# A change to a kernel

A Trainium2 kernel in raw Bass. Each change is traced through the code before it is run; then its result is given, and at the end why.

## The inputs

The reference program's inputs, by name, type and shape:

~~~text
L0_attn_x: float32 [8, 512, 256]
L0_attn_w_gate: float32 [256, 4]
L0_attn_w_q: float32 [256, 128]
L0_attn_w_k: float32 [4, 256, 128]
L0_attn_w_v: float32 [4, 256, 256]
L0_attn_w_gk1: float32 [4, 256, 16]
L0_attn_w_gk2: float32 [4, 16, 128]
L0_attn_b_gk: float32 [4, 128]
L0_attn_w_ks: float32 [256, 128]
L0_attn_w_vs: float32 [256, 256]
L0_attn_w_gk1s: float32 [256, 16]
L0_attn_w_gk2s: float32 [16, 128]
L0_attn_b_gks: float32 [128]
L0_attn_w_g: float32 [256, 256]
L0_attn_w_o: float32 [256, 256]
L0_attn_norm_w: float32 [64]
L0_ffn_Ws: float32 [256, 8]
L0_ffn_bs: float32 [8]
L0_ffn_W1: float32 [8, 256, 1024]
L0_ffn_b1: float32 [8, 1024]
L0_ffn_W2: float32 [8, 1024, 256]
L0_ffn_b2: float32 [8, 256]
~~~

## The kernel

This version passes the check below. Parts that the changes do not touch are left out, as marked.

~~~python
from contextlib import ExitStack
import concourse.bass as bass
from concourse import mybir
F32 = mybir.dt.float32
F32R = mybir.dt.float32r
BF16 = mybir.dt.bfloat16
I32 = mybir.dt.int32
U32 = mybir.dt.uint32
I8 = mybir.dt.int8
ALU = mybir.AluOpType
ACT = mybir.ActivationFunctionType
AX = mybir.AxisListType.X
NB, S0, D = 8, 512, 256
NT = NB * S0
NM, NH = 4, 4
CAP = 256
EPS = 1e-5
RW = 468
WQ, WG, WK, WV, WO, WN = 0, 212, 468, 1108, 2388, 2644
NE, FF = 8, 1024
OZ = NM * CAP
QSCALE = 32.0 ** -0.5
class Lane:
    def __init__(self, eng, sem):
        self.eng, self.sem, self.n, self.seen = eng, sem, 0, {}
    def wait(self, *tokens):
        for t in tokens:
            if t is not None and self.seen.get(t[0].name, 0) < t[1]:
                self.eng.wait_ge(t[0], t[1])
                self.seen[t[0].name] = t[1]
    def mark(self, ins):
        self.n += 1
        ins.then_inc(self.sem, 1)
        return self.sem, self.n
class Chan:
    def __init__(self, sem):
        self.sem, self.n = sem, 0
    def mark(self, ins):
        self.n += 16
        ins.then_inc(self.sem, 16)
        return self.sem, self.n
ORDER = "xgbkdpt"
def build(nc: bass.Bass, x, w_gate, w_q, w_k, w_v, w_gk1, w_gk2, b_gk, w_ks, w_vs, w_gk1s, w_gk2s, b_gks,
          w_g, w_o, norm_w, Ws, bs, W1, b1, W2, b2, out, lim32=1280.0, lim64=2048.0):
    with ExitStack() as ctx:
        scope = [ctx]
        def sb(name, shape, dt=F32):
            return scope[-1].enter_context(nc.sbuf_tensor(name, shape, dt))
        def sem(name):
            return ctx.enter_context(nc.semaphore(name))
        PE = Lane(nc.tensor, sem("s_pe"))
        V = Lane(nc.vector, sem("s_v"))
        A = Lane(nc.scalar, sem("s_a"))
        G = Lane(nc.gpsimd, sem("s_g"))
        SP = Lane(nc.sync, sem("s_sp"))
        pe, v, a, g, sp = nc.tensor, nc.vector, nc.scalar, nc.gpsimd, nc.sync
        rows_d = [nc.dram_tensor(f"rows_d{b}", (S0 + 1, RW), F32, kind="Internal").ap() for b in range(NB)]
        o_d = [nc.dram_tensor(f"o_d{b}", (OZ + 1, D), F32, kind="Internal").ap() for b in range(NB)]
        xn2_d = nc.dram_tensor("xn2_d", (NT, D + NE), F32, kind="Internal").ap()
        out_f = out.rearrange("b s d -> (b s) d")
        TX, TQ, KZ, VB, AB, OB, UT, PF = [
            ctx.enter_context(nc.psum_tensor(n, [128, 512], F32))
            for n in ("TX", "TQ", "KZ", "VB", "AB", "OB", "UT", "PF")]
        ident = sb("ident", [128, 128])
        Pr = sb("Pr", [128, NE, 32])
        krow = sb("krow", [128, 8, 3])
        prow = sb("prow", [128, 8, 3])
        sgn = sb("sgn", [128, 3])
        cthr = sb("cthr", [128, 3])
        blk1 = sb("blk1", [128, 128], BF16)
        blkS = sb("blkS", [128, 128], BF16)
        triS = sb("triS", [128, 128], BF16)
        difM = sb("difM", [128, 128], BF16)
        ic128 = sb("ic128", [128, 128], BF16)
        slot = sb("slot", [128, 32])
        n128 = sb("n128", [128, 32])
        gcol = sb("gcol", [128, 1])
        b1c = sb("b1c", [128, NE, 8])
        scope.append(ctx.enter_context(ExitStack()))
        epsc = sb("epsc", [128, 1])
        zrow = sb("zrow", [1, RW])
        sufU = sb("sufU", [128, 128], BF16)
        ones_b = sb("ones_b", [128, 128], BF16)
        ones_f = sb("ones_f", [128, 128])
        iota_s = sb("iota_s", [128, CAP], BF16)
        idv = sb("idv", [128, 2, 4], BF16)
        ltm = sb("ltm", [128, 4, 4, 4])
        scm = sb("scm", [128, 256])
        rsm = sb("rsm", [128, 16])
        moff = sb("moff", [128, 16])
        amask = sb("amask", [128, 4, 4, 32], I8)
        bdm = sb("bdm", [128, 4, 64])
        wh = sb("wh", [128, 2, WN], F32R)
        wl = sb("wl", [128, 2, WN], F32R)
        w2 = sb("w2", [128, 5, 128])
# ... lines 96 to 98 left out
        c_w = [Chan(sem(f"c_w{i}")) for i in range(8)]
        c_x = [Chan(sem(f"c_x{i}")) for i in range(3)]
        c_r = [Chan(sem(f"c_r{i}")) for i in range(2)]
        c_z = Chan(sem("c_z"))
        a.preload_act_table_set("natural_log_exp_and_others")
        tk = {}
        t0 = G.mark(g.memset(ident[:, :], 0.0))
        tk["eps"] = G.mark(g.memset(epsc[:, :], EPS))
        t1 = G.mark(g.memset(ones_b[:, :], 1.0))
        t2 = G.mark(g.memset(ones_f[:, :], 1.0))
        t3 = G.mark(g.memset(zrow[:, :], 0.0))
        t4 = G.mark(g.memset(w2[:, :, :], 0.0))
        tk["w2z"] = t4
        t5 = G.mark(g.memset(amask[:, :, :, :], 1))
        t6 = G.mark(g.memset(ltm[:, :, :, :], 1.0))
        t7 = G.mark(g.memset(scm[:, :], 1.0))
        t8 = G.mark(g.memset(rsm[:, :], 1.0))
        t8 = G.mark(g.memset(blk1[:, :], 1.0))
        t8 = G.mark(g.memset(difM[:, :], 0.0))
        t8 = G.mark(g.memset(gcol[:, :], 256.0))
        g.memset(sgn[:, 0:2], 1.0)
        g.memset(sgn[:, 2:3], -1.0)
        g.memset(cthr[:, 0:2], 512.0)
        g.memset(cthr[:, 2:3], -3072.0)
        for r in range(8):
            step = float(1 << (14 if r == 0 else 14 - 2 * r))
            for c in range(3):
                k = c + 1 if r else 1
                g.memset(krow[:, r, c:c + 1], step * (1 if c < 2 else -1))
                t8 = G.mark(g.memset(prow[:, r, c:c + 1], (k * step - 0.5) * (1 if c < 2 else -1)))
        G.wait(t8)
        g.affine_select(out=ident[:, :], in_=ident[:, :], compare_op=ALU.not_equal, fill=1.0, base=0,
                        pattern=[[-1, 128]], channel_multiplier=1)
        G.wait(t8)
        g.affine_select(out=sufU[:, :], in_=ones_b[:, :], compare_op=ALU.is_ge, fill=0.0, base=0,
                        pattern=[[-1, 128]], channel_multiplier=1)
        g.affine_select(out=amask[:, :, :, :], in_=amask[:, :, :, :], compare_op=ALU.is_ge, fill=0.0, base=0,
                        pattern=[[32, 4], [0, 4], [1, 32]], channel_multiplier=-1)
        t9 = G.mark(g.affine_select(out=bdm[:, :, :], in_=ones_f[:, :].rearrange("p (a c) -> p a c", a=2)[:, 0:1, :].to_broadcast([128, 4, 64]),
                                    compare_op=ALU.is_ge, fill=0.0, base=0,
                                    pattern=[[-32, 4], [0, 64]], channel_multiplier=1))
        v3 = "p (a c) -> p a c"
        t10 = G.mark(g.affine_select(out=blk1[:, :].rearrange(v3, c=16), in_=blk1[:, :].rearrange(v3, c=16), compare_op=ALU.is_ge,
                                     fill=0.0, base=0, pattern=[[-16, 8], [0, 16]], channel_multiplier=1))
        G.wait(t9, t10)
        t10 = G.mark(g.affine_select(out=blk1[:, :].rearrange(v3, c=16), in_=blk1[:, :].rearrange(v3, c=16), compare_op=ALU.is_ge,
                                     fill=0.0, base=15, pattern=[[16, 8], [0, 16]], channel_multiplier=-1))
        g.affine_select(out=triS[:, :], in_=ones_b[:, :], compare_op=ALU.is_gt, fill=0.0, base=0,
                        pattern=[[1, 128]], channel_multiplier=-1)
        t11 = G.mark(g.affine_select(out=difM[:, :], in_=difM[:, :], compare_op=ALU.not_equal, fill=1.0, base=0,
                                     pattern=[[-1, 128]], channel_multiplier=1))
        G.wait(t10, t11)
        g.affine_select(out=blkS[:, :], in_=blk1[:, :], compare_op=ALU.is_gt, fill=0.0, base=0,
                        pattern=[[1, 128]], channel_multiplier=-1)
        g.affine_select(out=difM[:, :], in_=difM[:, :], compare_op=ALU.not_equal, fill=-1.0, base=1,
                        pattern=[[-1, 128]], channel_multiplier=1)
        g.iota(ic128[:, :], pattern=[[1, 128]], base=0, channel_multiplier=0, allow_small_or_imprecise_dtypes=True)
        g.iota(slot[:, :], pattern=[[128, 32]], base=0, channel_multiplier=1, allow_small_or_imprecise_dtypes=True)
        g.iota(n128[:, :], pattern=[[-128, 32]], base=0, channel_multiplier=0, allow_small_or_imprecise_dtypes=True)
        for e in range(NE):
            t12 = G.mark(g.affine_select(out=gcol[:, :], in_=gcol[:, :], compare_op=ALU.not_equal,
                                         fill=0.0 if e == 0 else 256.0 - 4096.0, base=-16 * e, pattern=[[0, 1]],
                                         channel_multiplier=1))
            G.wait(t12)
        g.affine_select(out=bdm[:, :, :], in_=bdm[:, :, :], compare_op=ALU.is_ge, fill=0.0, base=31,
                        pattern=[[32, 4], [0, 64]], channel_multiplier=-1)
        g.affine_select(out=ltm[:, :, :, :], in_=ltm[:, :, :, :], compare_op=ALU.is_gt, fill=0.0, base=0,
                        pattern=[[0, 4], [1, 4], [-1, 4]], channel_multiplier=0)
        g.affine_select(out=scm[:, :], in_=scm[:, :], compare_op=ALU.is_gt, fill=0.0, base=0,
                        pattern=[[0, 2], [1, 128]], channel_multiplier=0)
        g.affine_select(out=rsm[:, :], in_=rsm[:, :], compare_op=ALU.is_gt, fill=0.0, base=0,
                        pattern=[[0, 4], [1, 4]], channel_multiplier=0)
        g.iota(iota_s[:, :], pattern=[[1, CAP]], base=0, channel_multiplier=0, allow_small_or_imprecise_dtypes=True)
        g.iota(idv[:, 0, :], pattern=[[0, 4]], base=0, channel_multiplier=1, allow_small_or_imprecise_dtypes=True)
        g.iota(idv[:, 1, :], pattern=[[128, 4]], base=-S0, channel_multiplier=0, allow_small_or_imprecise_dtypes=True)
        tk["const"] = G.mark(g.iota(moff[:, :], pattern=[[0, 4], [CAP, 4]], base=0, channel_multiplier=0,
                                    allow_small_or_imprecise_dtypes=True))
        tk["ident"] = tk["const"]
        SP.wait(t3)
        for b in range(NB):
            c_z.mark(sp.dma_start(rows_d[b][S0:S0 + 1, :], zrow[:, :]))
            tk["z"] = c_z.mark(sp.dma_start(o_d[b][OZ:OZ + 1, :], zrow[:, 0:D]))
        xs = [sb(f"xs{i}", [128, 4, D]) for i in range(3)]
        rows = sb("rows", [128, 4, RW])
        xTh = sb("xTh", [128, 2, 512], F32R)
# ... lines 184 to 209 left out
        idx = [sb(f"idx{i}", [128, 8], U32) for i in range(2)]
        XG = [sb(f"XG{i}", [128, 2, RW]) for i in range(2)]
# ... lines 212 to 214 left out
        hT = sb("hT", [128, 256])
# ... lines 216 to 224 left out
        qb = [sb(f"qb{i}", [128, 2, 4, 4, 32]) for i in range(2)]
        qh = [sb(f"qh{i}", [128, 2, 128]) for i in range(2)]
        vs = [sb(f"vs{i}", [128, 2, 256]) for i in range(2)]
        At = [sb(f"At{i}", [128, 4, 4, 32]) for i in range(2)]
# ... lines 229 to 238 left out
        c_o = [Chan(sem(f"c_o{i}")) for i in range(2)]
        free = {k: [] for k in ("TX", "TQ", "KZ", "VB", "OB", "UT")}
        free["AB"] = [V.mark(v.memset(AB[:, :], 0.0))]
        for i in range(2):
            G.mark(g.memset(At[i][:, :, :, :], 0.0))
            G.mark(g.memset(qb[i][:, :, :, :, :], 0.0))
        tmz = G.mark(g.memset(hT[:, :], 0.0))
        G.wait(tmz)
        tmz = G.mark(g.affine_select(out=hT[:, :], in_=hT[:, :], compare_op=ALU.not_equal, fill=-1.0, base=-16,
                                     pattern=[[0, 256]], channel_multiplier=1))
        scope.append(ctx.enter_context(ExitStack()))
        wraw = sb("wraw", [128, 2, WN])
        raw = wraw[:, :, :]
        b1r = sb("b1r", [64, 128])
        def load_x(b):
            while b >= 3 and ("xs_free", b) not in tk:
                yield "held"
            SP.wait(*tk.get(("xs_free", b), []))
            tk["x", b] = c_x[b % 3].mark(sp.dma_start(xs[b % 3][:, :, :], x[b].rearrange("(j p) d -> p j d", p=128)))
            yield
# ... lines 259 to 265 left out
        a.dma_start(raw[:, :, 208:212], w_gate.rearrange(kt, p=128)).then_inc(c_w[0].sem, 16)
        sp.dma_start(raw[:, :, 212:468], w_g.rearrange(kt, p=128)).then_inc(c_w[0].sem, 16)
        tk["wA"] = (c_w[0].sem, 16 * 6)
        sp.dma_start(raw[:, :, WK + 512:WK + 640], w_ks.rearrange(kt, p=128)).then_inc(c_w[1].sem, 16)
        sp.dma_start(raw[:, :, WV + 1024:WV + 1280], w_vs.rearrange(kt, p=128)).then_inc(c_w[1].sem, 16)
        tk["wS"] = (c_w[1].sem, 32)
        for k in range(2):
# ... lines 273 to 282 left out
        tk["w2"] = (c_w[3].sem, 64)
# ... lines 284 to 290 left out
        tk["ws"] = (c_w[5].sem, 32)
        def split(name, c0, c1, eng_hi, eng_lo, *after):
            eng_hi.wait(*after)
            if eng_hi is A:
                th = A.mark(a.activation(wh[:, :, c0:c1], raw[:, :, c0:c1], ACT.Copy))
            else:
                th = eng_hi.mark(eng_hi.eng.tensor_copy(wh[:, :, c0:c1], raw[:, :, c0:c1]))
            eng_lo.wait(th, *after)
            tk[name] = eng_lo.mark(eng_lo.eng.tensor_tensor(wl[:, :, c0:c1], raw[:, :, c0:c1],
                                                            wh[:, :, c0:c1].bitcast(F32), ALU.subtract))
# ... lines 301 to 305 left out
        def take(bank):
            while held[bank]:
                yield "held"
            held[bank] = True
        def give(bank, *tokens):
            free[bank], held[bank] = list(tokens), False
        def need(*keys):
            while any(k not in tk for k in keys):
                yield "held"
        def past(depth, name, i):
            return [(name, i)] if i >= depth else []
        def run_all(gen):
            for _ in gen:
                pass
        def proj(b):
# ... lines 321 to 387 left out
                tk["sg", b, jj] = G.mark(g.tensor_tensor(sg[s3][:, 2 * jj:2 * jj + 2, :], gcl[:, :, :], sgt[:, :, :], ALU.mult))
                tk["gcl_free",] = [tk["sg", b, jj]]
                yield
            SP.wait(tk["rows", b, 3], *tk.get(("rows_free", b), []))
            tk["rowsd", b] = c_r[b % 2].mark(sp.dma_start(
                rows_d[b][0:S0, :].rearrange("(j p) d -> p j d", p=128), rows[:, :, :]))
        def route(b):
            s2, s3 = b % 2, b % 3
            L = rows[:, :, 464:468]
            rd = tk.get(("route_free",), [])
            V.wait(tk["rows", b, 3], tk["const"], *rd)
            Lm = L.unsqueeze(3).to_broadcast([128, 4, 4, 4])
            Lj = L.unsqueeze(2).to_broadcast([128, 4, 4, 4])
# ... lines 401 to 418 left out
            yield from take("PF")
            PE.wait(tsb, tk["const"], *free["PF"])
            pe.matmul(PF[:, 0:16], sufU[:, :], selb[:, :], start=True, stop=False, skip_group_check=True)
            for d in range(1, 4):
# ... lines 423 to 458 left out
            tk["route", b] = V.mark(v.tensor_scalar(ridx[s3][:, :, :], wk2[s3][:, 0, :, :], float(OZ), None, ALU.add))
# ... lines 460 to 487 left out
            tk["idx", b] = V.mark(v.scalar_tensor_tensor(idx[s2][:, :].unsqueeze(2), sv[:, :, 0:1], float(S0), sv[:, :, 1:2],
                                                         ALU.add, ALU.add))
            tk["route_free",] = [tk["idx", b], tk["route", b]]
        tk["zeroed"] = tmz
        def prep():
            split("WS1", WK + 512, WK + 640, A, V, tk["wS"])
            split("WS2", WV + 1024, WV + 1280, A, V, tk["wS"])
            yield
            for u in range(NM):
                split(("WK", u), WK + 128 * u, WK + 128 * u + 128, A, V, tk["wM"])
                split(("WV", u), WV + 256 * u, WV + 256 * u + 256, A, V, tk["wM"])
                yield
            tk["WM"] = tk["WV", NM - 1]
            V.wait(tk["wO"])
            t = V.mark(v.tensor_scalar(raw[:, :, WO:WN], raw[:, :, WO:WN], nwc[:, 0:1], None, ALU.mult))
            split("WO", WO, WN, A, V, t)
            yield
            yield from take("PF")
            PE.wait(tb1, tk["ident"], *free["PF"])
            t = PE.mark(pe.transpose(PF[:, 0:64], b1r[:, :], ident[0:64, 0:64]))
            V.wait(t)
            tk["b1c"] = V.mark(v.tensor_copy(b1c[:, :, :].rearrange("p e f -> p (e f)"), PF[:, 0:64]))
            give("PF", tk["b1c"])
        SLOTS = [(b, u, h) for b in range(NB) for u, h in ((4, 0), (4, 1), (0, 0), (1, 0), (2, 0), (3, 0))]
        def gather(n):
# ... lines 513 to 515 left out
            mi = 4 * b + u
            s = mi % 2
            yield from need(("idx", b), ("rowsd", b), *past(2, "XG_free", mi))
            G.wait(tk["idx", b], tk["rowsd", b], tk["z"], *tk.get(("XG_free", mi), []))
            for h in range(2):
                t = c_g[s].mark(g.indirect_dma_start(
                    out=XG[s][:, h, :], out_offset=None, in_=rows_d[b][:, :],
# ... lines 523 to 527 left out
        def decays(n, general=False):
# ... lines 529 to 536 left out
            else:
                xh, xl = gTh[mi % 2], gTl[mi % 2]
                src = [XG[mi % 2][:, t, :] for t in range(2)]
                ready, hc = [tk["XG", mi]], 384 + 16 * u
            PE.wait(tk["ident"], *ready, *free["TQ"])
            for t in range(2):
                pe.transpose(TQ[:, 128 * t:128 * t + 128], src[t][:, 256:384], ident[:, :])
# ... lines 544 to 554 left out
                t2 = PE.mark(ins)
                tk["XG_free", mi + 2] = [t2]
            yield
            A.wait(t, tk["zeroed"], *tk.get(("hT_free",), []))
            th = A.mark(a.activation(hT[0:16, :], TQ[0:16, 256:512], ACT.Copy, scale=-1.0))
            A.wait(*tk.get(("qT_free", n), []))
            tk["q", n] = A.mark(a.activation(qT[s][:, :], TQ[:, 0:256], ACT.Copy))
            if not shared:
                A.wait(t2, *tk.get(("gT_free", mi), []))
                txv = TX[:, :].rearrange("p (k n) -> p k n", k=2)
                tx = A.mark(a.activation(xh[:, :, :], txv, ACT.Copy))
            yield
            PE.wait(tk["q", n], tk["w2"])
            tz = PE.mark(pe.matmul(TQ[:, 256:512], w2[:, u, :], hT[:, :], start=True, stop=True))
            tk["hT_free",] = [tz]
            if not shared:
                V.wait(tx, *tk.get(("gT_free", mi), []))
                tk["xT", n] = V.mark(v.tensor_tensor(xl[:, :, :], txv, xh[:, :, :].bitcast(F32), ALU.subtract))
                give("TX", tk["xT", n])
# ... lines 574 to 580 left out
            A.wait(t)
            t = A.mark(a.activation(spx[:, :], spx[:, :], ACT.Ln, bias=1.0))
            yield
            V.wait(t, tk["const"], *tk.get(("Cc_free",), []))
            t = V.mark(v.scalar_tensor_tensor(sps[:, :], TQ[:, 256:512], 0.0, spx[:, :], ALU.max, ALU.add))
            free["TQ"] = tk["spx_free",] = [t]
            V.wait(t)
# ... lines 588 to 609 left out
        def keys(n, general=False):
# ... lines 611 to 643 left out
            tqb = tqg = tqh
            yield
            if not general:
                yield from need(*past(2, "qb_free", n))
                V.wait(tkk, tk["Eq", n])
                for t in range(2):
                    tkk = V.mark(v.tensor_scalar(kb[s][:, t, 64:128], kb[s][:, t, 0:64], Eq[s][:, t, 63:64],
                                                 Eq[s][:, t, 127:128], ALU.mult, ALU.mult))
                V.wait(tk["q", n], *tk.get(("qb_free", n), []))
                G.wait(tk["Eq", n], *tk.get(("qb_free", n), []))
                for h in range(4):
                    r = slice(32 * h, 32 * h + 32)
                    L = G if h == 0 else V
# ... lines 657 to 685 left out
        def levels(n):
            s = n % 2
            kv = kb[s][:, :, :].rearrange("p t n -> p (t n)")[:, 0:256]
            qr = qb[0][:, :, :, :, :].rearrange("p t a h n -> p t (a h n)").rearrange("p t (h n) -> p t h n", h=4)
            for lv in range(9):
                L = 1 << min(lv, 6)
                PE.wait(tk["k", n], tk["qh", n])
                V.wait(tk["k", n], tk["qh", n], *tk.get(("lv",), []))
                if lv != 7:
                    w = 128 if lv == 8 else 2 * L
                    r = 127 if lv == 8 else L - 1
                    cv = Cc[:, :, :].rearrange("p t (a n) -> p (t a) n", n=w)
                    dv = Dd[:, :, :].rearrange("p t (a n) -> p (t a) n", n=w)
                    t = V.mark(v.tensor_tensor(dv, cv, cv[:, :, r:r + 1].to_broadcast([128, 256 // w, w]), ALU.subtract))
                    A.wait(t)
                    t = A.mark(a.activation(Dd[:, :, :], Dd[:, :, :], ACT.Abs))
                    A.wait(t)
                    t = A.mark(a.activation(Ek[0][:, :, :], Dd[:, :, :], ACT.Exp, scale=-1.0 / 16))
                    V.wait(t)
                    ev = Ek[0][:, :, :].rearrange("p t n -> p (t n)")
                    tkl = V.mark(v.tensor_tensor(kl[:, :], kv, ev, ALU.mult))
                    if lv == 8:
                        break
                for h in range(4):
                    r = slice(32 * h, 32 * h + 32)
                    qv = qT[s][r, :].rearrange("p (t n) -> p t n", t=2)
                    if lv == 7:
                        tqb = V.mark(v.tensor_copy(qr[r, :, h, :], qv))
                    else:
                        tqb = V.mark(v.tensor_tensor(qr[r, :, h, :], qv, Ek[0][r, :, :], ALU.mult))
                for t in range(2):
                    PE.wait(tqb, *free["AB"])
                    lhs = kv if lv == 7 else kl[:, :]
                    ta = PE.mark(pe.matmul(AB[:, :], lhs[:, 128 * t:128 * t + 128], qr[:, t, :, :], start=True, stop=True))
                    V.wait(ta, *tk.get(("At_free", t), []))
                    tat = V.mark(v.copy_predicated(At[t][:, :, :, :].rearrange("p h a n -> p h (a n)"),
                                                   lvm[:, lv:lv + 1, :].to_broadcast([128, 4, 128]),
                                                   AB[:, :].rearrange("p (h n) -> p h n", h=4)))
                    free["AB"] = [tat]
                tk["lv",] = [tat]
            tk["kl", n] = tkl
            tk["At", n, 0] = tk["At", n, 1] = tat
            tk["Cc_free",] = [tkl]
            tk["spx_free",] = [tkl]
            yield
        def back(n, general=False):
# ... lines 732 to 734 left out
            comes = shared and half == 1
            on = 2 if shared and half == 0 else 1
            bd = bdm[:, :, :].rearrange("p h n -> p (h n)")
            yield from need(("k", n))
            if general:
                yield from levels(n)
            def scores(t):
                PE.wait(tk["k", n], *tk["qb", n], *free["AB"])
                for c in range(4):
                    m0, m = (0, 32 * c + 32) if c < 2 else (64, 32 * c + 32)
                    ins = pe.matmul(AB[0:m, 128 * c:128 * c + 128], kb[s][:, t, m0:m0 + m], qb[s][:, t, c, :, :],
                                    start=True, stop=True)
                return PE.mark(ins)
            def causal(t, ta):
                V.wait(ta, *tk.get(("At_free", t), []))
                tk["At", n, t] = V.mark(v.copy_predicated(At[t][:, :, :, :].rearrange("p h a n -> p a h n"), amask[:, :, :, :],
                                                          AB[:, :].rearrange("p (a h n) -> p a h n", a=4, h=4)))
                free["AB"] = [tk["At", n, t]]
            def outputs(t, S_in):
                PE.wait(tk["At", n, t], tk["v", n], tk["qh", n], *(free["OB"] if t == 0 else []))
                oc = 256 * t
                if S_in is not None:
# ... lines 757 to 790 left out
                tk["qb_free", n + 2] = [ta]
            yield
            Si = state["i"]
            V.wait(tu, tk["qh", n])
            for t in range(on):
                eu, eg = 1.0 if general else ge[s][:, 0, t:t + 1], ge[s][:, 1, t:t + 1]
                So, Sp = (Si + t + 1) % 3, (Si + t) % 3
# ... lines 798 to 855 left out
        def tail(b):
            s2, s3 = b % 2, b % 3
            def fetch(jj, k):
                G.wait(tk["route", b], *[tk["od", b, u] for u in range(4)], *tk.get(("Rg_free", jj), []))
                for i in range(2):
                    tk["Rg", jj] = c_rg[jj].mark(g.indirect_dma_start(
                        out=Rg[jj][:, i, k, :], out_offset=None, in_=o_d[b][:, :],
                        in_offset=bass.IndirectOffsetOnAxis(ap=ridx[s3][:, k, 2 * jj + i:2 * jj + i + 1], axis=0)))
            yield from need(("route", b), ("osh", b, 1), *[("od", b, u) for u in range(4)], "WO", "b1c")
            for L in (G, V, A):
                L.wait(tk["WO"], tk["b1c"])
            for k in range(2):
                fetch(0, k)
# ... lines 869 to 1008 left out
            tk["Lr_free",] = [t]
            SP.wait(t)
            td = c_n2[s2].mark(sp.dma_start(xn2_d[b * S0:(b + 1) * S0, :].rearrange("(j p) d -> p j d", p=128),
                                            xr[s2][:, :, :]))
# ... lines 1013 to 1021 left out
        def judge():
            v.memset(lims[:, 0:1], lim32)
            t = V.mark(v.memset(lims[:, 1:2], lim64))
            V.wait(t, tk["Ce"])
            td0 = V.mark(v.tensor_copy(dif[:, :, :, 0:1], Ce[:, :, :, 0:1]))
            td1 = V.mark(v.tensor_tensor(dif[:, :, :, 1:4], Ce[:, :, :, 1:4], Ce[:, :, :, 0:3], ALU.subtract))
            V.wait(td0, td1)
            t = V.mark(v.tensor_tensor(Ce[:, :, :, 3:4], Ce[:, :, :, 3:4], Ce[:, :, :, 1:2], ALU.subtract))
            v.tensor_reduce(mxc[:, 0:1], dif[:, :, :, :].rearrange("p n t a -> p (n t a)"), AX, ALU.max)
            V.wait(t)
            t = V.mark(v.tensor_reduce(mxc[:, 1:2], Ce[:, :, :, 1:4:2].rearrange("p n t a -> p (n t) a"), mybir.AxisListType.XY, ALU.max))
            V.wait(t)
            t = V.mark(v.tensor_tensor(mxc[:, :], mxc[:, :], lims[:, :], ALU.is_gt))
            yield
            yield from take("KZ")
            PE.wait(t, *free["KZ"])
            for c in range(2):
                ins = pe.matmul(KZ[0:1, 0:1], ones_f[:, 0:1], mxc[:, c:c + 1], start=c == 0, stop=c == 1)
            t = PE.mark(ins)
            yield
            V.wait(t)
            tk["flag"] = V.mark(v.tensor_copy(flag[:, :], KZ[0:1, 0:1]))
            give("KZ", tk["flag"])
            yield
        n_all = range(6 * NB)
        streams = {
            "g": [gather(n) for n in n_all],
            "d": [decays(n) for n in n_all] + [judge()],
            "k": [keys(n) for n in n_all],
            "b": [back(n) for n in n_all],
            "p": [proj(0), prep(), route(0)] + [f(b) for b in range(1, NB) for f in (proj, route)],
            "t": [tail(b) for b in range(NB)],
            "x": [load_x(b) for b in range(1, NB)]}
        def step(todo):
            while todo:
                r = next(todo[0], "end")
                if r != "end":
                    return r != "held"
                todo.pop(0)
            return False
# ... lines 1062 to 1064 left out
        def settle():
            for L in (PE, V, A, G, SP):
                L.wait(tk["prob", NB - 1], *[tk["xn2d", r] for r in range(2)], *tk["x1_free", 0], *tk["x1_free", 1],
                       *[(X.sem, X.n) for X in (PE, V, A, G)])
        settle()
        for L in (PE, V, A, G, SP):
            L.wait(tk["flag"])
        rv = nc.values_load(flag[0:1, 0:1], min_val=0, max_val=256)
        with nc.If(rv != 0):
            keep = ("ident", "const", "WA", "WS2", "WM", "WO", "w2", "ws", "z", "zeroed", "eps", "b1c")
            for key in [x for x in tk if x not in keep and x[0] != "WV"]:
                del tk[key]
            for key in free:
                free[key] = []
            G.mark(g.memset(qb[0][:, :, :, :, :], 0.0))
            for lv in range(8):
                if lv == 7:
                    continue
                L = 1 << lv
# ... lines 1084 to 1110 left out
        PE, V, A, G, SP = [Lane(L.eng, sem(f"s2_{k}")) for k, L in zip(("pe", "v", "a", "g", "sp"), (PE, V, A, G, SP))]
        scope.pop().close()
        ctx.enter_context(nc.allow_low_precision(reason="integers up to 256"))
        PT = sb("PT", [128, 256])
# ... lines 1115 to 1126 left out
        base = sb("base", [128, 3])
# ... lines 1128 to 1140 left out
        XE = [sb(f"XE{i}", [128, 4, D + NE]) for i in range(2)]
# ... lines 1142 to 1157 left out
        def load_w(e):
            s = e % 2
            SP.wait(*fr.get(("Wr", e), []))
            c_W[s].mark(sp.dma_start(Wr[s][:, 0:2048].rearrange("p (k f) -> p k f", k=2), W1[e].rearrange("(k p) f -> p k f", p=128)))
            fr["Wd", e] = c_W[s].mark(sp.dma_start(Wr[s][:, 2048:4096].rearrange("p (f d) -> p f d", d=256),
                                                   W2[e].rearrange("(f p) d -> p f d", p=128)))
# ... lines 1164 to 1167 left out
        t1 = V.mark(v.memset(onesr[:, :], 1.0))
# ... lines 1169 to 1177 left out
        t2 = V.mark(v.tensor_copy(keyH[:, :], kint[:, :]))
# ... lines 1179 to 1227 left out
        t1 = V.mark(v.tensor_scalar(gtm[:, :], keyL[:, :], cur[0][:, 0:1], None, ALU.is_gt, ALU.add, accum_out=cnt[:, 0:1]))
        t2 = V.mark(v.tensor_scalar(eqm[:, :], keyL[:, :], cur[0][:, 0:1], None, ALU.is_equal, ALU.add, accum_out=cnt[:, 1:2]))
        PE.wait(t2)
        pe.matmul(KZ[:, 0:1], blk1[:, :], cnt[:, 0:1], start=True, stop=False, skip_group_check=True)
        t3 = PE.mark(pe.matmul(KZ[:, 0:1], blkS[:, :], cnt[:, 1:2], start=False, stop=True, skip_group_check=True))
        V.wait(t2)
        t4 = V.mark(v.tensor_tensor_scan(rnk[:, :], onesr[:, :], eqm[:, :], 0.0, op0=ALU.mult, op1=ALU.add))
# ... lines 1235 to 1246 left out
        t1 = V.mark(v.tensor_copy(cpre[:, :], KZ[:, 0:1]))
        t2 = V.mark(v.tensor_copy(rhsD[:, 0:256], KZ[:, 256:512]))
        v.tensor_tensor(rhsD[:, 256:257], csel[:, 255:256], KZ[:, 511:512], ALU.subtract)
        t3 = V.mark(v.tensor_copy(rhsD[:, 257:258], gcol[:, :]))
        V.wait(t1)
        t4 = V.mark(v.tensor_scalar(thr[:, :], n128[:, :], cpre[:, 0:1], None, ALU.add))
# ... lines 1253 to 1272 left out
        def gather2(e):
            for k in range(4):
                G.wait(fr["idx", e, k], *(fr.get(("XE", e), []) if k == 0 else []))
                fr["XEd", e, k] = c_e[k].mark(g.indirect_dma_start(
                    out=XE[e % 2][:, k, :], out_offset=None, in_=xn2_d[:, :],
                    in_offset=bass.IndirectOffsetOnAxis(ap=idx2[e % 3][:, k:k + 1], axis=0)))
            yield
# ... lines 1280 to 1297 left out
        def split_w(e):
            s, r = e % 3, e % 2
            for c in range(0, 4096, 512):
                A.wait(fr["Wd", e], *fr.get(("W", e), []))
                th = A.mark(a.activation(Wh[s][:, c:c + 512], Wr[r][:, c:c + 512], ACT.Copy))
                G.wait(th, fr["Wd", e])
                fr["Ws", e] = G.mark(g.tensor_tensor(Wl[s][:, c:c + 512], Wr[r][:, c:c + 512],
                                                     Wh[s][:, c:c + 512].bitcast(F32), ALU.subtract))
                fr["Wr", e + 2] = [fr["Ws", e]]
                yield
        HB = [KZ, VB]
        YB = [[AB, OB], [UT, PF]]
        LAG = 2
# ... lines 1311 to 1403 left out
_INS = ['L0_attn_x', 'L0_attn_w_gate', 'L0_attn_w_q', 'L0_attn_w_k', 'L0_attn_w_v', 'L0_attn_w_gk1', 'L0_attn_w_gk2',
# ... lines 1405 to 1407 left out
_OUTS = [((8, 512, 256), 'float32')]
def kernel(**inputs):
# ... lines 1410 to 1415 left out
    for name in _INS:
# ... lines 1417 to 1420 left out
        args.append(nc.dram_tensor(f"in_{name}_dram", a.shape, _mybir.dt.from_np(a.dtype), kind="ExternalInput").ap())
    for i, (shape, dtype) in enumerate(_OUTS):
        dt = _mybir.dt.from_np(_np.dtype(dtype))
        args.append(nc.dram_tensor(f"out_{i}_dram", shape, dt, kind="ExternalOutput").ap())
# ... lines 1425 to 1429 left out
~~~

## The check

Each version is built for the chip and then run in the instruction-level simulator with its race detector on. The run must end, and the outputs must be finite and agree with the reference within bounds. A version can fail by a data race, a semaphore race, a deadlock, NaN or inf, wrong values, a read of memory that it has not written, or a refusal by the build. The simulator fills memory that was never written with NaN and refuses most reads of bytes that still belong to an earlier tile.

## Change 1, to the kernel above

~~~diff
--- before.py
+++ after.py
@@ -99,85 +99,94 @@
         c_w = [Chan(sem(f"c_w{i}")) for i in range(8)]
         c_x = [Chan(sem(f"c_x{i}")) for i in range(3)]
         c_r = [Chan(sem(f"c_r{i}")) for i in range(2)]
-        c_z = Chan(sem("c_z"))
+        c_z = [Chan(sem(f"c_z{i}")) for i in range(2)]
         a.preload_act_table_set("natural_log_exp_and_others")
         tk = {}
-        t0 = G.mark(g.memset(ident[:, :], 0.0))
+        def pick(view, fill, op, base, pattern, mult=0):
+            return G.mark(g.affine_select(out=view, in_=view, compare_op=op, fill=fill, base=base, pattern=pattern,
+                                          channel_multiplier=mult))
+        t = G.mark(g.memset(ident[:, :], 0.0))
         tk["eps"] = G.mark(g.memset(epsc[:, :], EPS))
-        t1 = G.mark(g.memset(ones_b[:, :], 1.0))
-        t2 = G.mark(g.memset(ones_f[:, :], 1.0))
-        t3 = G.mark(g.memset(zrow[:, :], 0.0))
-        t4 = G.mark(g.memset(w2[:, :, :], 0.0))
-        tk["w2z"] = t4
-        t5 = G.mark(g.memset(amask[:, :, :, :], 1))
-        t6 = G.mark(g.memset(ltm[:, :, :, :], 1.0))
-        t7 = G.mark(g.memset(scm[:, :], 1.0))
-        t8 = G.mark(g.memset(rsm[:, :], 1.0))
-        t8 = G.mark(g.memset(blk1[:, :], 1.0))
-        t8 = G.mark(g.memset(difM[:, :], 0.0))
-        t8 = G.mark(g.memset(gcol[:, :], 256.0))
-        g.memset(sgn[:, 0:2], 1.0)
-        g.memset(sgn[:, 2:3], -1.0)
-        g.memset(cthr[:, 0:2], 512.0)
-        g.memset(cthr[:, 2:3], -3072.0)
-        for r in range(8):
-            step = float(1 << (14 if r == 0 else 14 - 2 * r))
-            for c in range(3):
-                k = c + 1 if r else 1
-                g.memset(krow[:, r, c:c + 1], step * (1 if c < 2 else -1))
-                t8 = G.mark(g.memset(prow[:, r, c:c + 1], (k * step - 0.5) * (1 if c < 2 else -1)))
-        G.wait(t8)
-        g.affine_select(out=ident[:, :], in_=ident[:, :], compare_op=ALU.not_equal, fill=1.0, base=0,
-                        pattern=[[-1, 128]], channel_multiplier=1)
-        G.wait(t8)
-        g.affine_select(out=sufU[:, :], in_=ones_b[:, :], compare_op=ALU.is_ge, fill=0.0, base=0,
-                        pattern=[[-1, 128]], channel_multiplier=1)
-        g.affine_select(out=amask[:, :, :, :], in_=amask[:, :, :, :], compare_op=ALU.is_ge, fill=0.0, base=0,
-                        pattern=[[32, 4], [0, 4], [1, 32]], channel_multiplier=-1)
-        t9 = G.mark(g.affine_select(out=bdm[:, :, :], in_=ones_f[:, :].rearrange("p (a c) -> p a c", a=2)[:, 0:1, :].to_broadcast([128, 4, 64]),
-                                    compare_op=ALU.is_ge, fill=0.0, base=0,
-                                    pattern=[[-32, 4], [0, 64]], channel_multiplier=1))
-        v3 = "p (a c) -> p a c"
-        t10 = G.mark(g.affine_select(out=blk1[:, :].rearrange(v3, c=16), in_=blk1[:, :].rearrange(v3, c=16), compare_op=ALU.is_ge,
-                                     fill=0.0, base=0, pattern=[[-16, 8], [0, 16]], channel_multiplier=1))
-        G.wait(t9, t10)
-        t10 = G.mark(g.affine_select(out=blk1[:, :].rearrange(v3, c=16), in_=blk1[:, :].rearrange(v3, c=16), compare_op=ALU.is_ge,
-                                     fill=0.0, base=15, pattern=[[16, 8], [0, 16]], channel_multiplier=-1))
-        g.affine_select(out=triS[:, :], in_=ones_b[:, :], compare_op=ALU.is_gt, fill=0.0, base=0,
-                        pattern=[[1, 128]], channel_multiplier=-1)
-        t11 = G.mark(g.affine_select(out=difM[:, :], in_=difM[:, :], compare_op=ALU.not_equal, fill=1.0, base=0,
-                                     pattern=[[-1, 128]], channel_multiplier=1))
-        G.wait(t10, t11)
-        g.affine_select(out=blkS[:, :], in_=blk1[:, :], compare_op=ALU.is_gt, fill=0.0, base=0,
-                        pattern=[[1, 128]], channel_multiplier=-1)
-        g.affine_select(out=difM[:, :], in_=difM[:, :], compare_op=ALU.not_equal, fill=-1.0, base=1,
-                        pattern=[[-1, 128]], channel_multiplier=1)
-        g.iota(ic128[:, :], pattern=[[1, 128]], base=0, channel_multiplier=0, allow_small_or_imprecise_dtypes=True)
-        g.iota(slot[:, :], pattern=[[128, 32]], base=0, channel_multiplier=1, allow_small_or_imprecise_dtypes=True)
-        g.iota(n128[:, :], pattern=[[-128, 32]], base=0, channel_multiplier=0, allow_small_or_imprecise_dtypes=True)
-        for e in range(NE):
-            t12 = G.mark(g.affine_select(out=gcol[:, :], in_=gcol[:, :], compare_op=ALU.not_equal,
-                                         fill=0.0 if e == 0 else 256.0 - 4096.0, base=-16 * e, pattern=[[0, 1]],
-                                         channel_multiplier=1))
-            G.wait(t12)
-        g.affine_select(out=bdm[:, :, :], in_=bdm[:, :, :], compare_op=ALU.is_ge, fill=0.0, base=31,
-                        pattern=[[32, 4], [0, 64]], channel_multiplier=-1)
-        g.affine_select(out=ltm[:, :, :, :], in_=ltm[:, :, :, :], compare_op=ALU.is_gt, fill=0.0, base=0,
-                        pattern=[[0, 4], [1, 4], [-1, 4]], channel_multiplier=0)
-        g.affine_select(out=scm[:, :], in_=scm[:, :], compare_op=ALU.is_gt, fill=0.0, base=0,
-                        pattern=[[0, 2], [1, 128]], channel_multiplier=0)
-        g.affine_select(out=rsm[:, :], in_=rsm[:, :], compare_op=ALU.is_gt, fill=0.0, base=0,
-                        pattern=[[0, 4], [1, 4]], channel_multiplier=0)
-        g.iota(iota_s[:, :], pattern=[[1, CAP]], base=0, channel_multiplier=0, allow_small_or_imprecise_dtypes=True)
-        g.iota(idv[:, 0, :], pattern=[[0, 4]], base=0, channel_multiplier=1, allow_small_or_imprecise_dtypes=True)
-        g.iota(idv[:, 1, :], pattern=[[128, 4]], base=-S0, channel_multiplier=0, allow_small_or_imprecise_dtypes=True)
-        tk["const"] = G.mark(g.iota(moff[:, :], pattern=[[0, 4], [CAP, 4]], base=0, channel_multiplier=0,
-                                    allow_small_or_imprecise_dtypes=True))
-        tk["ident"] = tk["const"]
-        SP.wait(t3)
-        for b in range(NB):
-            c_z.mark(sp.dma_start(rows_d[b][S0:S0 + 1, :], zrow[:, :]))
-            tk["z"] = c_z.mark(sp.dma_start(o_d[b][OZ:OZ + 1, :], zrow[:, 0:D]))
+        tk["w2z"] = G.mark(g.memset(w2[:, :, :], 0.0))
+        G.wait(t)
+        tk["ident"] = pick(ident[:, :], 1.0, ALU.not_equal, 0, [[-1, 128]], 1)
+        def constants():
+            t = G.mark(g.memset(zrow[:, :], 0.0))
+            tk["zrow"] = t
+            g.memset(scm[:, :], 1.0)
+            t = G.mark(g.memset(hT[:, :], 0.0))
+            G.wait(t)
+            pick(scm[:, :], 0.0, ALU.is_gt, 0, [[0, 2], [1, 128]])
+            tk["scm"] = pick(hT[:, :], -1.0, ALU.not_equal, -16, [[0, 256]], 1)
+            yield
+            g.memset(ones_b[:, :], 1.0)
+            g.memset(ltm[:, :, :, :], 1.0)
+            t = G.mark(g.memset(rsm[:, :], 1.0))
+            G.wait(t)
+            pick(rsm[:, :], 0.0, ALU.is_gt, 0, [[0, 4], [1, 4]])
+            pick(ltm[:, :, :, :], 0.0, ALU.is_gt, 0, [[0, 4], [1, 4], [-1, 4]])
+            g.affine_select(out=sufU[:, :], in_=ones_b[:, :], compare_op=ALU.is_ge, fill=0.0, base=0,
+                            pattern=[[-1, 128]], channel_multiplier=1)
+            g.iota(idv[:, 0, :], pattern=[[0, 4]], base=0, channel_multiplier=1, allow_small_or_imprecise_dtypes=True)
+            g.iota(idv[:, 1, :], pattern=[[128, 4]], base=-S0, channel_multiplier=0, allow_small_or_imprecise_dtypes=True)
+            g.iota(moff[:, :], pattern=[[0, 4], [CAP, 4]], base=0, channel_multiplier=0,
+                   allow_small_or_imprecise_dtypes=True)
+            tk["const"] = G.mark(g.iota(iota_s[:, :], pattern=[[1, CAP]], base=0, channel_multiplier=0,
+                                        allow_small_or_imprecise_dtypes=True))
+            yield
+            for i in range(2):
+                g.memset(qb[i][:, :, :, :, :], 0.0)
+                t = G.mark(g.memset(At[i][:, :, :, :], 0.0))
+            tk["zeroed"] = t
+            yield
+            g.memset(bdm[:, :, :], 1.0)
+            t = G.mark(g.memset(amask[:, :, :, :], 1))
+            G.wait(t)
+            t = pick(bdm[:, :, :], 0.0, ALU.is_ge, 0, [[-32, 4], [0, 64]], 1)
+            tk["amask"] = pick(amask[:, :, :, :], 0.0, ALU.is_ge, 0, [[32, 4], [0, 4], [1, 32]], -1)
+            G.wait(t)
+            tk["bdm"] = pick(bdm[:, :, :], 0.0, ALU.is_ge, 31, [[32, 4], [0, 64]], -1)
+            yield
+        def constants2():
+            yield from need("const")
+            G.wait(tk["const"])
+            g.memset(ones_f[:, :], 1.0)
+            g.memset(blk1[:, :], 1.0)
+            g.memset(difM[:, :], 0.0)
+            g.memset(sgn[:, 0:2], 1.0)
+            g.memset(sgn[:, 2:3], -1.0)
+            g.memset(cthr[:, 0:2], 512.0)
+            g.memset(cthr[:, 2:3], -3072.0)
+            t = G.mark(g.memset(gcol[:, :], 256.0))
+            G.wait(t)
+            blk = blk1[:, :].rearrange("p (a c) -> p a c", c=16)
+            t = pick(blk, 0.0, ALU.is_ge, 0, [[-16, 8], [0, 16]], 1)
+            G.wait(t)
+            t = pick(blk, 0.0, ALU.is_ge, 15, [[16, 8], [0, 16]], -1)
+            g.affine_select(out=triS[:, :], in_=ones_b[:, :], compare_op=ALU.is_gt, fill=0.0, base=0,
+                            pattern=[[1, 128]], channel_multiplier=-1)
+            t11 = pick(difM[:, :], 1.0, ALU.not_equal, 0, [[-1, 128]], 1)
+            G.wait(t, t11)
+            g.affine_select(out=blkS[:, :], in_=blk1[:, :], compare_op=ALU.is_gt, fill=0.0, base=0,
+                            pattern=[[1, 128]], channel_multiplier=-1)
+            pick(difM[:, :], -1.0, ALU.not_equal, 1, [[-1, 128]], 1)
+            yield
+            g.iota(ic128[:, :], pattern=[[1, 128]], base=0, channel_multiplier=0, allow_small_or_imprecise_dtypes=True)
+            g.iota(slot[:, :], pattern=[[128, 32]], base=0, channel_multiplier=1, allow_small_or_imprecise_dtypes=True)
+            g.iota(n128[:, :], pattern=[[-128, 32]], base=0, channel_multiplier=0, allow_small_or_imprecise_dtypes=True)
+            for e in range(NE):
+                t = pick(gcol[:, :], 0.0 if e == 0 else 256.0 - 4096.0, ALU.not_equal, -16 * e, [[0, 1]], 1)
+                G.wait(t)
+            yield
+            for r in range(8):
+                step = float(1 << (14 if r == 0 else 14 - 2 * r))
+                for c in range(3):
+                    k = c + 1 if r else 1
+                    g.memset(krow[:, r, c:c + 1], step * (1 if c < 2 else -1))
+                    t = G.mark(g.memset(prow[:, r, c:c + 1], (k * step - 0.5) * (1 if c < 2 else -1)))
+                if r % 2:
+                    yield
+            tk["const2"] = t
         xs = [sb(f"xs{i}", [128, 4, D]) for i in range(3)]
         rows = sb("rows", [128, 4, RW])
         xTh = sb("xTh", [128, 2, 512], F32R)
@@ -239,13 +248,6 @@
         c_o = [Chan(sem(f"c_o{i}")) for i in range(2)]
         free = {k: [] for k in ("TX", "TQ", "KZ", "VB", "OB", "UT")}
         free["AB"] = [V.mark(v.memset(AB[:, :], 0.0))]
-        for i in range(2):
-            G.mark(g.memset(At[i][:, :, :, :], 0.0))
-            G.mark(g.memset(qb[i][:, :, :, :, :], 0.0))
-        tmz = G.mark(g.memset(hT[:, :], 0.0))
-        G.wait(tmz)
-        tmz = G.mark(g.affine_select(out=hT[:, :], in_=hT[:, :], compare_op=ALU.not_equal, fill=-1.0, base=-16,
-                                     pattern=[[0, 256]], channel_multiplier=1))
         scope.append(ctx.enter_context(ExitStack()))
         wraw = sb("wraw", [128, 2, WN])
         raw = wraw[:, :, :]
@@ -388,11 +390,14 @@
                 tk["sg", b, jj] = G.mark(g.tensor_tensor(sg[s3][:, 2 * jj:2 * jj + 2, :], gcl[:, :, :], sgt[:, :, :], ALU.mult))
                 tk["gcl_free",] = [tk["sg", b, jj]]
                 yield
-            SP.wait(tk["rows", b, 3], *tk.get(("rows_free", b), []))
+            SP.wait(tk["rows", b, 3], tk["zrow"], *tk.get(("rows_free", b), []))
+            c_r[b % 2].mark(sp.dma_start(rows_d[b][S0:S0 + 1, :], zrow[:, :]))
+            tk["oz", b] = c_z[b % 2].mark(sp.dma_start(o_d[b][OZ:OZ + 1, :], zrow[:, 0:D]))
             tk["rowsd", b] = c_r[b % 2].mark(sp.dma_start(
                 rows_d[b][0:S0, :].rearrange("(j p) d -> p j d", p=128), rows[:, :, :]))
         def route(b):
             s2, s3 = b % 2, b % 3
+            yield from need("const")
             L = rows[:, :, 464:468]
             rd = tk.get(("route_free",), [])
             V.wait(tk["rows", b, 3], tk["const"], *rd)
@@ -488,7 +493,6 @@
             tk["idx", b] = V.mark(v.scalar_tensor_tensor(idx[s2][:, :].unsqueeze(2), sv[:, :, 0:1], float(S0), sv[:, :, 1:2],
                                                          ALU.add, ALU.add))
             tk["route_free",] = [tk["idx", b], tk["route", b]]
-        tk["zeroed"] = tmz
         def prep():
             split("WS1", WK + 512, WK + 640, A, V, tk["wS"])
             split("WS2", WV + 1024, WV + 1280, A, V, tk["wS"])
@@ -516,7 +520,7 @@
             mi = 4 * b + u
             s = mi % 2
             yield from need(("idx", b), ("rowsd", b), *past(2, "XG_free", mi))
-            G.wait(tk["idx", b], tk["rowsd", b], tk["z"], *tk.get(("XG_free", mi), []))
+            G.wait(tk["idx", b], tk["rowsd", b], *tk.get(("XG_free", mi), []))
             for h in range(2):
                 t = c_g[s].mark(g.indirect_dma_start(
                     out=XG[s][:, h, :], out_offset=None, in_=rows_d[b][:, :],
@@ -555,7 +559,7 @@
                 t2 = PE.mark(ins)
                 tk["XG_free", mi + 2] = [t2]
             yield
-            A.wait(t, tk["zeroed"], *tk.get(("hT_free",), []))
+            A.wait(t, tk["scm"], *tk.get(("hT_free",), []))
             th = A.mark(a.activation(hT[0:16, :], TQ[0:16, 256:512], ACT.Copy, scale=-1.0))
             A.wait(*tk.get(("qT_free", n), []))
             tk["q", n] = A.mark(a.activation(qT[s][:, :], TQ[:, 0:256], ACT.Copy))
@@ -581,7 +585,7 @@
             A.wait(t)
             t = A.mark(a.activation(spx[:, :], spx[:, :], ACT.Ln, bias=1.0))
             yield
-            V.wait(t, tk["const"], *tk.get(("Cc_free",), []))
+            V.wait(t, tk["scm"], *tk.get(("Cc_free",), []))
             t = V.mark(v.scalar_tensor_tensor(sps[:, :], TQ[:, 256:512], 0.0, spx[:, :], ALU.max, ALU.add))
             free["TQ"] = tk["spx_free",] = [t]
             V.wait(t)
@@ -644,12 +648,12 @@
             tqb = tqg = tqh
             yield
             if not general:
-                yield from need(*past(2, "qb_free", n))
+                yield from need("zeroed", *past(2, "qb_free", n))
                 V.wait(tkk, tk["Eq", n])
                 for t in range(2):
                     tkk = V.mark(v.tensor_scalar(kb[s][:, t, 64:128], kb[s][:, t, 0:64], Eq[s][:, t, 63:64],
                                                  Eq[s][:, t, 127:128], ALU.mult, ALU.mult))
-                V.wait(tk["q", n], *tk.get(("qb_free", n), []))
+                V.wait(tk["q", n], tk["zeroed"], *tk.get(("qb_free", n), []))
                 G.wait(tk["Eq", n], *tk.get(("qb_free", n), []))
                 for h in range(4):
                     r = slice(32 * h, 32 * h + 32)
@@ -735,7 +739,7 @@
             comes = shared and half == 1
             on = 2 if shared and half == 0 else 1
             bd = bdm[:, :, :].rearrange("p h n -> p (h n)")
-            yield from need(("k", n))
+            yield from need(("k", n), "bdm")
             if general:
                 yield from levels(n)
             def scores(t):
@@ -746,7 +750,7 @@
                                     start=True, stop=True)
                 return PE.mark(ins)
             def causal(t, ta):
-                V.wait(ta, *tk.get(("At_free", t), []))
+                V.wait(ta, tk["zeroed"], tk["amask"], *tk.get(("At_free", t), []))
                 tk["At", n, t] = V.mark(v.copy_predicated(At[t][:, :, :, :].rearrange("p h a n -> p a h n"), amask[:, :, :, :],
                                                           AB[:, :].rearrange("p (a h n) -> p a h n", a=4, h=4)))
                 free["AB"] = [tk["At", n, t]]
@@ -791,7 +795,7 @@
                 tk["qb_free", n + 2] = [ta]
             yield
             Si = state["i"]
-            V.wait(tu, tk["qh", n])
+            V.wait(tu, tk["qh", n], tk["bdm"])
             for t in range(on):
                 eu, eg = 1.0 if general else ge[s][:, 0, t:t + 1], ge[s][:, 1, t:t + 1]
                 So, Sp = (Si + t + 1) % 3, (Si + t) % 3
@@ -856,7 +860,7 @@
         def tail(b):
             s2, s3 = b % 2, b % 3
             def fetch(jj, k):
-                G.wait(tk["route", b], *[tk["od", b, u] for u in range(4)], *tk.get(("Rg_free", jj), []))
+                G.wait(tk["route", b], tk["oz", b], *[tk["od", b, u] for u in range(4)], *tk.get(("Rg_free", jj), []))
                 for i in range(2):
                     tk["Rg", jj] = c_rg[jj].mark(g.indirect_dma_start(
                         out=Rg[jj][:, i, k, :], out_offset=None, in_=o_d[b][:, :],
@@ -1022,6 +1026,8 @@
         def judge():
             v.memset(lims[:, 0:1], lim32)
             t = V.mark(v.memset(lims[:, 1:2], lim64))
+            yield from need("const2")
+            PE.wait(tk["const2"])
             V.wait(t, tk["Ce"])
             td0 = V.mark(v.tensor_copy(dif[:, :, :, 0:1], Ce[:, :, :, 0:1]))
             td1 = V.mark(v.tensor_tensor(dif[:, :, :, 1:4], Ce[:, :, :, 1:4], Ce[:, :, :, 0:3], ALU.subtract))
@@ -1049,8 +1055,8 @@
             "d": [decays(n) for n in n_all] + [judge()],
             "k": [keys(n) for n in n_all],
             "b": [back(n) for n in n_all],
-            "p": [proj(0), prep(), route(0)] + [f(b) for b in range(1, NB) for f in (proj, route)],
-            "t": [tail(b) for b in range(NB)],
+            "p": [constants(), proj(0), prep(), route(0)] + [f(b) for b in range(1, NB) for f in (proj, route)],
+            "t": [constants2()] + [tail(b) for b in range(NB)],
             "x": [load_x(b) for b in range(1, NB)]}
         def step(todo):
             while todo:
@@ -1071,7 +1077,7 @@
             L.wait(tk["flag"])
         rv = nc.values_load(flag[0:1, 0:1], min_val=0, max_val=256)
         with nc.If(rv != 0):
-            keep = ("ident", "const", "WA", "WS2", "WM", "WO", "w2", "ws", "z", "zeroed", "eps", "b1c")
+            keep = ("ident", "const", "const2", "zrow", "scm", "amask", "bdm", "WA", "WS2", "WM", "WO", "w2", "ws", "zeroed", "eps", "b1c")
             for key in [x for x in tk if x not in keep and x[0] != "WV"]:
                 del tk[key]
             for key in free:
~~~

### Trace

1. The diff, in order.
 - `c_z` becomes two channels.
 - A helper `pick` is added. Only the `ident`, `epsc` and `w2` fills stay up front.
 - The other constants move into generators `constants` (`zrow, scm, hT, ones_b, ltm, rsm, sufU, idv, moff, iota_s, qb, At, bdm, amask`) and `constants2` (`ones_f, blk1, difM, sgn, cthr, gcol, triS, blkS, ic128, slot, n128, krow, prow`).
 - The old `At`/`qb`/`hT` fills and `tk["zeroed"] = tmz` go.
 - `proj` now issues the two zero-row DMAs per batch, on `c_r[b % 2]` and `c_z[b % 2]`.
 - `route`, `keys`, `back` and `judge` gain `need`s. Waits change in `proj`, `gather`, `decays`, `keys`, `causal`, `back`, `fetch` and `judge`.
 - Stream lists and `keep` change.

2. Names at call time. `constants` uses `hT`, `qb` and `At`, and `constants2` uses `need`, all defined further down. Both are generators, and their bodies run only when the streams start, after those definitions. `pick` runs at once on `ident`, which exists.

3. `ident`: `t = G.mark(memset(ident))`, two more memsets, `G.wait(t)`, then `pick`. The read-modify-write is behind its memset, and `tk["ident"]` is the mark of the final write.

4. First block of `constants`: memset `zrow` (marked), `scm` (unmarked), `hT` (marked as `t`), `G.wait(t)`. Is the unmarked `scm` fill finished? Each Q7 core takes Pool instructions in order over its own partitions, so once all cores have completed the later `hT` fill, the earlier one is finished too. `tk["scm"]` marks the pick of `hT`, issued after the pick of `scm`, so it covers both.

5. Second block: `ones_b`, `ltm` and `rsm` are filled, with a wait on `rsm`'s mark. Then come picks of `rsm` and `ltm`, `sufU` from `ones_b`, and iotas into two disjoint slices of `idv`, into `moff` and into `iota_s`. `tk["const"]` marks the last iota, `iota_s`. In `route`, `V.wait(..., tk["const"])` and `PE.wait(tsb, tk["const"])` cover `ltm`, `rsm`, `moff`, `idv` and `sufU`.

6. `bdm`: formerly selected from broadcast `ones_f`. Now it is memset to 1.0, then pick `[[-32,4],[0,64]]` with multiplier 1, a wait, then base 31 with multiplier -1. Head 1 keeps p-32 >= 0 and 63-p >= 0, partitions 32 to 63, as before. `amask` has the same pattern `[[32,4],[0,4],[1,32]]`, multiplier -1.

7. `blk1` in `constants2`: `G.wait` on the `gcol` mark, first pick, wait, second pick, then `triS` and a `difM` pick, `G.wait(t, t11)`, `blkS` and the second `difM` pick. `triS` reads `ones_b` after `G.wait(tk["const"])`. The `gcol` loop waits after each of its eight picks; at e=0 it reads a fill already waited for. Values match the removed text. `krow`/`prow` for r=0, 1 and 7 use the same expressions.

8. Can a consumer be emitted before its token exists? "p" is `[constants(), proj(0), ...]`, so every `constants` token exists before `proj(0)` emits anything. `decays` reads `tk["scm"]` directly; its opening is partly unseen, but printed shared slots come first and consume `proj` results. `back` and `route` add `need("bdm")` and `need("const")`; `keys` adds `need("zeroed")`. `constants2` is held until `const`, then advances freely, and `tail(0)` follows it. `judge` is held until `const2`, which depends on no `judge` result. No printed cycle among streams appears.

9. The old `A.wait(t, tk["zeroed"])` also ordered others after the `qb`/`At` fills. Now A waits for `scm`. V regains it with `V.wait(tk["q", n], tk["zeroed"], ...)` in `keys` and with `causal`'s wait. G, for h == 0, has only `G.wait(tk["Eq", n], ...)`. Is G's write to `qb` ordered after its own memset? In `constants`, the `amask` memset is marked after `zeroed`, and `G.wait(t)` on it stands before the `bdm` pick. That wait reaches a count above `zeroed`, before `proj(0)` and so before any `keys`. The G to G case closes there.

10. PE reads `hT`: `PE.wait(tk["q", n], ...)` comes from A, which waited for `scm`, and the `hT` pick is inside `scm`. PE reads `qb` behind `tk["qb", n]` and `At` behind `tk["At", n, t]`, both produced after `zeroed`. `bdm` is read after `V.wait(tu, tk["qh", n], tk["bdm"])`; `V.wait(..., tk["amask"])` covers the mask. Reads in `outputs` are partly left out.

11. `rows_d` zero row: `SP.wait(..., tk["zrow"], ...)`, then two increments of 16 on `c_r[b % 2]` per batch. b=0: zero row 16, rows 32, token 32. b=2: token 64; b=6: 128. The printed consumer waits for the pair's total, so mixed completions cannot satisfy it early. Batch b+2 can join early only if `rowsd b` was never awaited; the single `rows` tile must be rewritten for b+1 after that DMA has read it, which `rows_free` is evidently for (its setter is left out).

12. `o_d` zero row: `c_z[0]` gives oz 0 = 16, oz 2 = 32, oz 6 = 64. `fetch` waits for oz b. Can oz 2's increments meet the wait for 16? SP issues oz 2 after `tk["rows", 2, 3]` and does not itself wait for oz 0. The Trainium skill warns about two DMAs in flight on one semaphore. An order must come through G: `fetch` of batch 0 puts the wait for oz 0 in G's stream.

13. Does batch 2's projection lie behind that? `SLOTS` puts all six slots of batch 0 before batch 1's shared ones. `rows` is single, as are `xTh` and `gcl`, so `proj(2)` needs batch 1's readers gone, about when `tail(0)` has started. G's first `sg` product of `proj(2)` then follows the batch 0 `fetch`, and `gcl_free` passes that to the producer of later rows. For b>=3, `load_x` waits for `xs_free`, apparently released from batch b-3's tail, which does not alone order b-2. The linking lines of `proj` and the scheduler order are left out; this stays the residual doubt rather than a shown fault.

14. `fetch` waits `tk["oz", b]`, so the zero row is present for dropped tokens. `gather` no longer needs `z`: the `rowsd` total includes its zero row.

15. `judge`: `PE.wait(tk["const2"])` precedes the matmul reading `ones_f`. The second phase reads `blk1`, `blkS` and `gcol` after `settle`, which waits for G's latest count.

16. Guarded branch: `keep` holds `const2, zrow, scm, amask, bdm, zeroed`. `oz` is deleted, and a rerun `proj` sets it again. The rerun list is left out, but `WA` is kept, which serves `proj`.

17. Operands: Pool touches only SBUF here and DMA sources are SBUF; no new tile is allocated.

18. Weighing: no printed line shows an unordered access, a missing token or a changed value. The riskiest new access is the reuse of `c_z[b % 2]` by oz b+2 before the wait for oz b; a semaphore race would be the first failure if that chain is absent. The riskiest memory access, G's `qb` write, is closed by `G.wait(t)` on the `amask` fill. The forecast is a pass.

Verdict before the run: it passes the check (chance of passing: 77 in 100).

### Result

The version passed the check.

## Why change 1 passed

A near version read memory that it had not written, or went out of bounds:

~~~text
RuntimeError: Attempt to read data for sbuf tensor ones_b (id: 24) accessed memory that's uninitialized
~~~

From that version to this one:

~~~diff
--- before.py
+++ after.py
@@ -149,4 +149,6 @@
             yield
         def constants2():
+            yield from need("const")
+            G.wait(tk["const"])
             g.memset(ones_f[:, :], 1.0)
             g.memset(blk1[:, :], 1.0)
~~~

The easiest break is `triS` in `constants2`, which reads `ones_b`. The fill `g.memset(ones_b[:, :], 1.0)` now stands in another generator, `constants`, after that generator's first `yield`. `constants` heads stream "p" and `constants2` heads stream "t".

In this version `yield from need("const")` holds `constants2` until `tk["const"]` exists, and that token is set after the `ones_b` fill has been emitted. `G.wait(tk["const"])` then orders completion. The mark is on the `iota_s` iota, issued after the `ones_b` memset on the same Pool queue.

The near version lacks exactly these two lines. Nothing held `constants2`, so its first trip runs through the `triS` select up to its first `yield`. One trip of "p" has emitted only the `zrow`, `scm` and `hT` work. Likely "t" took its first trip before "p" took its second. The stepping loop is left out, but the message names `ones_b` as uninitialized, and `triS` is the only printed read of it in `constants2`. The deciding rule is the simulator's: an `affine_select` that reads unwritten SBUF bytes is refused.

The other moved constants are covered by the tokens `scm`, `const`, `zeroed`, `amask`, `bdm`, `zrow` and `const2`, each waited for in at least one printed consumer; the second phase relies on `settle` instead.

The trace in hindsight. The forecast was right. Step 7 closes the deciding read ("`triS` reads `ones_b` after `G.wait(tk["const"])`"), and step 8 gives the emission hold, `constants2` "held until `const`". Step 18 ranked `c_z` reuse and the `qb` write as riskiest and did not list `ones_b` among them. Steps 8, 10, 11, 13 and 16 rest partly on left-out lines. The pass, with the race detector on, settles the doubt of steps 12 and 13 about `c_z[b % 2]` for the executed path; timing on a chip was not run.

To carry over. When constant set-up is split into interleaved generators, check for each tile that one generator reads and another writes that the reader is held until the write has been emitted, and also waits for its completion.
